# A change to a kernel

A Trainium2 kernel in raw Bass. Each change is traced through the code before it is run; then its result is given, and at the end why.

## The inputs

From the reference program:

~~~python
kernel_name = 'mk_gnn_resnorm_d2_gnn_r8_ce1a88'
~~~

The reference program's inputs, by name, type and shape:

~~~text
x: float32 [6250, 256]
src: int32 [206250]
dst: int32 [206250]
edge_attr_128: float32 [206250, 128]
edge_attr_64: float32 [206250, 64]
L0_gnn_W_message: float32 [320, 256]
L0_gnn_mlp_W0: float32 [256, 256]
L0_gnn_mlp_b0: float32 [256]
L0_gnn_mlp_W1: float32 [256, 256]
L0_gnn_mlp_b1: float32 [256]
L0_gnn_mlp_W2: float32 [256, 256]
L0_gnn_mlp_b2: float32 [256]
L0_gnn_ln_aggr_scale: float32 [256]
L0_gnn_ln_aggr_bias: float32 [256]
L0_gnn_ln_out_scale: float32 [256]
L0_gnn_ln_out_bias: float32 [256]
L1_gnn_w_W: float32 [256, 256]
L1_gnn_w_b: float32 [256]
L1_gnn_ew_W: float32 [128, 256]
L1_gnn_ew_b: float32 [256]
L1_gnn_a_W: float32 [768, 1]
L1_gnn_a_b: float32 [1]
~~~

## The kernel

This version passes the check below. Parts that the changes do not touch are left out, as marked.

~~~python
from contextlib import ExitStack
import concourse.bass as bass
from concourse import mybir
ALU = mybir.AluOpType
ACT = mybir.ActivationFunctionType
F32 = mybir.dt.float32
BF16 = mybir.dt.bfloat16
I32 = mybir.dt.int32
U32 = mybir.dt.uint32
U16 = mybir.dt.uint16
AX = mybir.AxisListType
P = 128
GC = 7
TURN = 4
L = 16
U = 2
TILES = L * U
EB = 4
SUMS = (5, 5, 5, 4, 4, 4, 4, 4)
HR = 4
SA = sum(SUMS)
NB_SUMS = len(SUMS)
# ... lines 23 to 37 left out
def build(nc, a, n_nodes, n_edges):
    z = sizes(n_nodes, n_edges)
    NT, NB, GP, RT, EP, NPM, NCH = (z[n] for n in ("tiles", "blocks", "gp", "rec_tiles", "passes", "most_passes", "chunks"))
    USED, NTA = z["used"], z["sum_tiles"]
    NH = NB + 1
    D = a["x"].shape[1]
    DE0 = a["edge64"].shape[2]
    W0 = D + DE0
    KC = D // P
    HW = D + 2
    NS = NT // L
    NGC = RT // GC
# ... lines 50 to 54 left out
    NBP = NB + NB % 2
# ... lines 56 to 60 left out
    with ExitStack() as top:
        def sb(name, shape, dt=F32, ctx=top):
            return ctx.enter_context(nc.sbuf_tensor(name, shape, dt))
        def sem(name, ctx=top):
# ... lines 65 to 73 left out
        pairs = [top.enter_context(nc.psum_tensor(f"bank{i}", [P, 1024], F32)) for i in range(4)]
        banks = [pairs[i // 2][:, i % 2 * 512:(i % 2 + 1) * 512] for i in range(8)]
        opened = sem("opened")
        def wait_alone(eng, *waits):
            waits = [(on, eng.to_reg(count)) for on, count in waits]
            eng.wait_ge(opened, 1)
            for on, count in waits:
                eng.wait_ge(on, count)
# ... lines 82 to 89 left out
        lane = sb("lane", [P, 1])
        ident = sb("ident", [P, P])
        ones = sb("ones", [P, P])
# ... lines 93 to 104 left out
        ones_bf = sb("ones_bf", [P, P], BF16)
# ... lines 106 to 109 left out
        mid = top.enter_context(ExitStack())
        hi_f = sb("hi_f", [P, NT], BF16, mid)
        key = sb("key", [P, 3, NT], BF16, mid)
        r_all = sb("r_all", [P, NT + TILES], F32, mid)
# ... lines 114 to 120 stand in the diff
            clear_after(ctx)
            dst_i = sb("dst_i", [P, NT], I32, ctx)
            hi_i = sb("hi_i", [P, NT], I32, ctx)
            low_i = sb("low_i", [P, NT], I32, ctx)
# ... lines 125 to 170 left out
            block_f = sb("block_f", [P, NPM + 1], F32, ctx)
# ... lines 172 to 187 left out
            PACK = 512 // NB
# ... lines 189 to 191 left out
            def _(sp):
                sp.dma_start(dst_g[:], a["dst_groups"]).then_inc(idx_in, 16)
                sp.dma_start(dst_i[:], a["dst"]).then_inc(idx_in, 16)
                sp.dma_start(hi_i[:], a["src"]).then_inc(idx_in, 16)
                sp.dma_start(src_i[:], a["src"][:, 0:NTA]).then_inc(idx_in, 16)
                sp.wait_ge(blank_ready, 1)
                for n in range(2):
                    sp.dma_start(recs[n * SPAN:(n + 1) * SPAN, :].rearrange("(p t) w -> p (t w)", p=P), blank[:]).then_inc(blanked, 16)
                sp.wait_ge(blanked, 2 * 16)
            @block.gpsimd
            def _(pool):
# ... lines 203 to 205 left out
                nc.gpsimd.iota(gnum_ci[:], pattern=[[1, max(NGC, NPM)]], base=0, channel_multiplier=0).then_inc(iota_done, 1)
# ... lines 207 to 210 left out
            def _(pe):
# ... lines 212 to 217 left out
                for g in range(NS):
                    pe.wait_ge(here_ready, g + 1)
                    bank, at = banks[g // PACK % 2], g % PACK * NB
# ... lines 221 to 226 left out
                nc.tensor.matmul(banks[2][:, 0:NGC], ones[0:NB, :], past[0:NB, :], start=True, stop=True).then_inc(sums_ready, 1)
            @block.scalar
            def _(act):
                for j in range(-(-NS // PACK)):
                    n = min(PACK, NS - j * PACK)
                    act.wait_ge(counted, j * PACK + n)
                    nc.scalar.copy(cnt_bc[:, j * PACK:j * PACK + n, :].rearrange("p g b -> p (g b)"),
                                   banks[j % 2][:, 0:n * NB]).then_inc(kept, 1)
            @block.vector
            def _(dve):
                done = [0]
                def link(ins):
                    done[0] += 1
                    ins.then_inc(dve_done, 1)
                    dve.wait_ge(dve_done, done[0])
# ... lines 242 to 320 left out
                link(v.tensor_scalar(done_p, gnum_c[:, 0:NPM], end_col[:, 0:1], None, ALU.is_ge))
                link(v.tensor_scalar(jumps_p, done_p, jump_col[:, 0:1], None, ALU.mult))
                v.memset(zrow[:], 0.0).then_inc(passed_ready, 1)
                link(v.memset(block_f[:, 0:1], float(NB)))
                link(v.tensor_scalar(edges_i, gnum_c[64:65, 0:NPM], float(EP + 1), None, ALU.min))
                for j, (n, c, many) in enumerate(PIECES):
                    dve.wait_ge(tables_ready, j + 1)
# ... lines 328 to 334 stand in the diff
                link(v.tensor_tensor(base_go[:, :, 1], block_f[:, 1:NPM + 1], block_f[:, 0:NPM], ALU.is_equal))
                link(v.tensor_scalar(base_go[:, :, 0], block_f[:, 1:NPM + 1], float(P), None, ALU.mult))
                for g in range(NS):
                    if g >= 2:
                        dve.wait_ge(counted, g - 1)
                    v.tensor_tensor(in_pairs(here[g % 2][:]), pairs_over(iota_b[:], L),
                                    over_pairs(hi_two[:, g * L:(g + 1) * L, :], NBP), ALU.is_equal).then_inc(here_ready, 1)
# ... lines 342 to 380 left out
                link(v.tensor_scalar(redo[:], over[:], float(NS - 1), 1.0, ALU.mult, ALU.add))
                dve.wait_ge(sums_ready, 1)
                link(v.tensor_scalar(end_col[:], cum[:, NB - 1:NB], float(TURN - 1), None, ALU.add))
                link(v.tensor_copy(turns_i[:], end_col[:]))
                link(v.tensor_scalar(turns_i[:], turns_i[:], TURN.bit_length() - 1, None, ALU.logical_shift_right))
                link(v.tensor_scalar(c_turns[:, 0:1], turns_i[:], 2, None, ALU.max))
                link(v.tensor_scalar(c_turns[:, 1:2], c_turns[:, 0:1], 1, None, ALU.subtract))
# ... lines 388 to 394 stand in the diff
            w_msg = sb("w_msg", [P, KC + 1, D], F32, ctx)
            w_mlp = sb("w_mlp", [P, 3, KC, D], F32, ctx)
            b_mlp = sb("b_mlp", [P, 2, KC], F32, ctx)
            b_out = sb("b_out", [1, D], F32, ctx)
            w_node = sb("w_node", [P, KC, D], F32, ctx)
            rows = sb("rows", [P, SA, W0], F32, ctx)
            row["a_edge"], row["ew_b"] = rows[:, 0, 0:D], rows[:, 1, 0:D]
            hot = [sb(f"hot{u}", [P, max(SUMS), P], F32, ctx) for u in range(HR)]
            picked = [sb(f"picked{j}", [P, max(SUMS)], I32, ctx) for j in range(NB_SUMS)]
            rel = sb("rel", [P, SA], F32, ctx)
            base_cur = sb("base_cur", [P, 1], F32, ctx)
            go = sb("go", [P, 1], F32, ctx)
            feats = sb("feats", [P, 2 * EB * P], F32, ctx)
            unused = sb("unused", [P, EB, D + 2], BF16, ctx)
# ... lines 409 to 415 left out
            hb = sb("hb", [P, TILES, NBP], BF16, ctx)
# ... lines 417 to 433 left out
            rstd = sb("rstd", [P, 1], F32, ctx)
            std = sb("std", [P, 1], F32, ctx)
            spare = sb("spare", [P, 1], F32, ctx)
            eps = [sb(f"eps{n}", [P, 1], F32, ctx) for n in range(3)]
            h_t = sb("h_t", [P, KC, P], F32, ctx)
            x1_cur = u_n
            x1_t = h_t
            tab = sb("tab", [P, HW], F32, ctx)
            p_cur = sb("p_cur", [P, 1], F32, ctx)
            w_in = sem("w_in", ctx)
            consts = sem("consts", ctx)
            dve_done = sem("dve_done2", ctx)
            f_in = [sem(f"f_in{k}", ctx) for k in range(2)]
            x_in = [sem(f"x_in{j}", ctx) for j in range(NB_SUMS)]
            e_in = [sem(f"e_in{j}", ctx) for j in range(NB_SUMS)]
# ... lines 449 to 455 stand in the diff
            block = ctx.enter_context(nc.Block())
            TR, TRI = banks[6][:, 0:(KC + 1) * P], banks[6][:, (KC + 1) * P:(KC + 1) * P + NB * U]
            ND, YT = banks[7][:, 0:D], banks[7][:, D:2 * D]
            SORT, TURNED, S_PS = banks[4][:, 0:3 * N2], banks[4][0:N2, 3 * N2:3 * N2 + P], banks[5][:, 0:W0]
            assert 3 * N2 + P <= 512
            Y0, LOG0, SUM0 = 2 * EB, EB, NB_SUMS
            STARTS = [sum(SUMS[:j]) for j in range(NB_SUMS)]
            BATCH = [j for j, n in enumerate(SUMS) for _ in range(n)]
            FIRST, LAST = 3, 30
            SUM_AT = [FIRST + s * (LAST - FIRST + 1) // SA for s in range(SA)]
# ... lines 466 to 471 stand in the diff
            def edges_at(eng, p):
                return eng.value_load(edges_i[:, bass.ds(p, 1)], min_val=0, max_val=EP + 1)
            @block.sync
            def _(sp):
                def load(dst, src):
                    sp.dma_start(dst, src).then_inc(w_in, 16)
                load(w_edge[:, 0:D], a["ew_W"])
                for n, name in enumerate(("a_tgt", "a_nbr", "a_edge")):
                    load(row[name], a["a_W"][n:n + 1, :].to_broadcast([P, D]))
                for name in ("w_b", "ew_b", "aggr_scale", "aggr_bias", "out_scale", "out_bias"):
                    load(row[name], a[name].to_broadcast([P, D]))
                load(ab_col[:], a["a_b"].to_broadcast([P, 1]))
                for c in range(KC):
                    load(w_msg[:, c, :], a["W_message"][c * P:(c + 1) * P, :])
                    load(w_node[:, c, :], a["w_W"][c * P:(c + 1) * P, :])
                    for n in range(3):
                        load(w_mlp[:, n, c, :], a[f"mlp_W{n}"][c * P:(c + 1) * P, :])
                load(w_msg[0:DE0, KC, :], a["W_message"][D:D + DE0, :])
                for n in range(2):
                    load(b_mlp[:, n, :], a[f"mlp_b{n}"])
                load(b_out[:], a["mlp_b2"])
                def load_x(p):
                    sp.wait_ge(nx["x1"], p)
                    d = block_at(sp, p)
                    sp.dma_start(x_blk[:], a["x"][bass.ds(d * P, P), :]).then_inc(nx["x"], 16)
                n = count_of(sp)
                with sp.Fori(0, n) as p:
                    load_x(p)
                    e = edges_at(sp, p)
                    t0 = tile_at(sp, p)
                    for c in range(TILES // EB):
                        sp.wait_ge(o["y_ready"], p * TILES + (c * EB - EB + Y0))
                        sp.dma_start(feats[:, c % 2 * EB * P:(c % 2 + 1) * EB * P],
                                     a["edge128"][:, bass.ds(e * (TILES * P) + c * EB * P, EB * P)]).then_inc(f_in[c % 2], 16)
                        j, at = c, STARTS[c]
# ... lines 507 to 513 stand in the diff
                p_ = nc.gpsimd
                def write(p, u):
                    wait_alone(pool, (o["rows_ready"], p * U + (u + 1)), (o["at_ready"], p * U + (u + 1)), (rows_out, p * (U * 16) + u * 16))
                    pool.indirect_dma_start(out=recs, out_offset=bass.IndirectOffsetOnAxis(ap=at_now[u][0:N2, :].bitcast(U32), axis=0),
                                            in_=out_rows[u][0:N2, :], in_offset=None).then_inc(rows_out, 16)
                def gathers(p, *batches):
                    for j in batches:
                        wait_alone(pool, (o["picked_ready"], p * NB_SUMS + (j + 1)), (o["summed"], p * NB_SUMS + (j + 1)))
                        for s in range(SUMS[j]):
                            pool.indirect_dma_start(
# ... lines 524 to 529 stand in the diff
                with pool.Fori(0, n) as p:
                    gathers(p, 0)
                    write(p, 0)
                    gathers(p, 1, 2)
                    write(p, 1)
                    gathers(p, 3, 4, 5, 6, 7)
                for m in range(2):
                    for u in range(U):
                        write(n + m, u)
                pool.wait_ge(rows_out, n * (U * 16) + 2 * U * 16)
# ... lines 540 to 557 stand in the diff
                            continue
                        j = BATCH[s]
                        if s == 0:
                            pe.wait_ge(nx["s"], p + 1)
# ... lines 562 to 566 left out
                        ins = mm(S_PS, hot[j % HR][:, s - STARTS[j], :], rows[:, s, :], start=(s == 0), stop=(s == SA - 1),
                                 skip_group_check=True)
                        if s == STARTS[j] + SUMS[j] - 1:
                            ins.then_inc(o["summed"], 1)
                def triangle(p):
                    pe.wait_ge(o["tot_ready"], p + 1)
                    pe.wait_ge(o["tri_kept"], p)
# ... lines 574 to 577 left out
                def sort(w, u, tiles):
# ... lines 579 to 583 left out
                    for t in tiles:
                        at = u * L + t
# ... lines 586 to 589 left out
                def turn_rows(w, u):
                    pe.wait_ge(o["packed"], w * U + (u + 1))
                    for n in range(3):
                        ins = mm(TURNED, sorted_bf[:, n, :], ident_bf[:], start=(n == 0), stop=(n == 2), skip_group_check=True)
                    ins.then_inc(o["turned"], 1)
                def turn_s(d):
                    pe.wait_ge(nx["s"], d + 1)
                    for c in range(KC):
                        nc.tensor.transpose(TR[:, c * P:(c + 1) * P], s_cur[:, c * P:(c + 1) * P], ident[:])
# ... lines 599 to 604 stand in the diff
                       stop=True).then_inc(nx["agg"], 1)
                def turn(out, src, done):
                    for c in range(KC):
                        ins = nc.tensor.transpose(out[:, c * P:(c + 1) * P], src(c), ident[:])
                    ins.then_inc(nx[done], 1)
                def layer(n, before):
                    def fn(d):
                        pe.wait_ge(nx[before], d + 1)
                        for m in range(KC):
                            out = YT[:, m * P:(m + 1) * P]
                            for c in range(KC):
                                mm(out, w_mlp[:, n, c, m * P:(m + 1) * P], h_t[:, c, :], start=(c == 0), stop=False)
                            ins = mm(out, ident[:], h_t[:, m, :], start=False, stop=True)
                        ins.then_inc(nx[f"y{n}"], 1)
                    return fn
                def turn_h0(d):
                    pe.wait_ge(nx["h0"], d + 1)
                    turn(TR, lambda c: u_n[:, c * P:(c + 1) * P], "h0ps")
                def back(d):
                    pe.wait_ge(nx["res1"], d + 1)
                    for c in range(KC):
                        mm(ND[:, 0:D], h_t[:, c, :], w_mlp[:, 2, c, :], start=(c == 0), stop=False, skip_group_check=True)
                    for c in range(KC):
                        mm(ND[:, c * P:(c + 1) * P], h_t[:, c, :], ident[:], start=False, stop=False, skip_group_check=True)
                    mm(ND[:, 0:D], ones[0:1, :], b_out[:], start=False, stop=True, skip_group_check=True).then_inc(nx["back"], 1)
                def turn_x1(d):
                    pe.wait_ge(nx["x1"], d + 1)
                    turn(YT, lambda c: x1_cur[:, c * P:(c + 1) * P], "x1ps")
                def hidden(d):
                    pe.wait_ge(nx["x1t"], d + 1)
                    for c in range(KC):
                        ins = mm(ND[:, 0:D], x1_t[:, c, :], w_node[:, c, :], start=(c == 0), stop=(c == KC - 1))
                    ins.then_inc(nx["hid"], 1)
                node = {3: turn_s, 6: messages, 12: turn_h0, 15: layer(0, "h0t"), 18: layer(1, "res0"), 21: back, 28: turn_x1, 31: hidden}
                def body(p):
                    for kk in range(TILES):
                        edge(p, kk)
                        add_rows(p, kk)
                        for u, first in enumerate((4, 13)):
                            if first <= kk < first + 4:
# ... lines 645 to 657 stand in the diff
                for u in range(U):
                    sort(n, u, tuple(range(L)))
                    turn_rows(n, u)
                for kk in sorted(node):
                    node[kk](n)
# ... lines 663 to 674 stand in the diff
                    for u in range(U):
                        ins = s.copy(hb[:, u * L:(u + 1) * L, 0:NB], hf[:, u::U, 1:L + 1].rearrange("p b t -> p t b"))
                    ins.then_inc(o["hb_ready"], 1)
                def keep_triangle(p):
                    act.wait_ge(o["tri_ready"], p + 1)
                    for u in range(U):
                        ins = s.copy(hf[:, u::U, 0], TRI[:, u * NB:(u + 1) * NB])
                    ins.then_inc(o["tri_kept"], 1)
                def pack(w, u):
                    act.wait_ge(o["sorted"], w * U + (u + 1))
                    s.copy(sorted_bf[:].rearrange("p n c -> p (n c)"), SORT).then_inc(o["packed"], 1)
                def keep_rows(w, u):
                    act.wait_ge(o["turned"], w * U + (u + 1))
                    act.wait_ge(rows_out, w * (U * 16) + (u + 1) * 16)
                    s.copy(out_rows[u][0:N2, :], TURNED).then_inc(o["rows_ready"], 1)
                def take_s(d):
                    act.wait_ge(nx["sps"], d + 1)
                    s.copy(s_t[:, 0:KC * P], TR[:, 0:KC * P])
                    s.copy(s_t[0:DE0, KC * P:(KC + 1) * P], TR[0:DE0, KC * P:(KC + 1) * P]).then_inc(nx["st"], 1)
                def take_h0(d):
                    act.wait_ge(nx["h0ps"], d + 1)
                    s.copy(h_t[:].rearrange("p c n -> p (c n)"), TR[:, 0:KC * P]).then_inc(nx["h0t"], 1)
                def take_x1(d):
                    act.wait_ge(nx["x1ps"], d + 1)
                    s.copy(x1_t[:].rearrange("p c n -> p (c n)"), YT).then_inc(nx["x1t"], 1)
# ... lines 700 to 706 stand in the diff
                def deviation(*norms):
                    def fn(d):
                        for n in norms:
# ... lines 710 to 732 stand in the diff
                    body(p)
# ... lines 734 to 742 stand in the diff
                done = [0]
                def link(ins):
                    done[0] += 1
# ... lines 746 to 752 stand in the diff
                link(v.memset(keep[:], 1.0))
# ... lines 754 to 762 stand in the diff
                dve.wait_ge(w_in, W_LOADS * 16)
                link(v.tensor_tensor_reduce(junk, w_edge[:, 0:D], row["a_edge"], 1.0, 0.0, ALU.mult, ALU.add,
                                            w_edge[:, D:D + 1]))
# ... lines 766 to 768 left out
                link(v.tensor_copy(b_edge[:, 0:D], row["ew_b"]))
                link(v.tensor_tensor_reduce(junk, row["ew_b"], row["a_edge"], 1.0, 0.0, ALU.mult, ALU.add,
                                            b_edge[:, D:D + 1]))
                link(v.tensor_scalar(w_edge[:, D:D + 1], w_edge[:, D:D + 1], SLOPE, None, ALU.mult))
# ... lines 773 to 778 stand in the diff
                    v.tensor_tensor(hf[:, :, 1:L + 1].rearrange("p (b u) t -> p b u t", u=U),
                                    hi_f[:, bass.ds(at, TILES)].rearrange("p (u t) -> p u t", u=U).unsqueeze(1).to_broadcast([P, NB, U, L]),
                                    iota_bt[:].rearrange("p b (u t) -> p b u t", u=U), ALU.is_equal).then_inc(o["hf_ready"], 1)
                def totals(p, n):
# ... lines 783 to 786 left out
                    else:
                        wait_alone(dve, (o["folded"], p * 2 + n))
                        low, high = fold[:, :, 0:wide], fold[:, :, wide:2 * wide]
                    v.tensor_tensor(fold[:, :, 0:wide], low, high, ALU.add).then_inc(o["folded" if n < 2 else "tot_ready"], 1)
                SCANS = tuple(NB * U * n // 4 for n in range(5))
                def scan(p, n):
                    if n == 0:
                        wait_alone(dve, (o["tri_kept"], p + 1))
                    flat, piece = "p b t -> p (b t)", slice(SCANS[n], SCANS[n + 1])
# ... lines 796 to 816 left out
                def rank_pairs(p):
                    wait_alone(dve, (o["ranked"], p * 2 + 1))
                    v.tensor_copy(rank_two[:], rank[:].unsqueeze(2).to_broadcast([P, TILES, 2])).then_inc(o["ranked"], 1)
                SLOT_TILES = TILES // 4
                def slots(p, n):
# ... lines 822 to 824 left out
                    v.tensor_tensor(in_pairs(slot[:, tiles, :]), pairs_over(one_up[:], SLOT_TILES), over_pairs(rank_two[:, tiles, :], P),
                                    ALU.is_equal).then_inc(o["slot_ready"], 1)
                def key_pairs(p, at):
                    v.tensor_copy(key_two[:], key[:, :, bass.ds(at, TILES)].unsqueeze(3).to_broadcast([P, 3, TILES, 2])
                                  ).then_inc(o["keys_ready"], 1)
                def tag_keys(p, n):
                    if n == 0:
                        wait_alone(dve, (o["keys_ready"], p + 1), (o["hb_ready"], p + 1), (o["sorted"], p * U + U))
# ... lines 833 to 835 left out
                def split_logits(w, at):
                    wait_alone(dve, (o["logit_ready"], w * TILES + LOG0))
                    v.tensor_tensor(r_rest[:], r_cur[:], r_cur[:].bitcast(BF16)[:, 1::2], ALU.subtract).then_inc(o["parts_ready"], 1)
                    v.tensor_copy(r_all[:, bass.ds(at, TILES)], r_cur[:])
                    v.tensor_copy(r_two[:, 0, :, :], upper(r_cur))
                    wait_alone(dve, (o["parts_ready"], w * 2 + 1))
                    v.tensor_copy(r_two[:, 1, :, :], upper(r_rest))
                    v.tensor_tensor(r_two[:, 2, :, :], r_rest[:].unsqueeze(2).to_broadcast([P, TILES, 2]), upper(r_rest), ALU.subtract
                                    ).then_inc(o["parts_ready"], 1)
                    wait_alone(dve, (o["parts_ready"], w * 2 + 2))
# ... lines 846 to 849 left out
                def place(w, u, e):
                    dve.wait_ge(rows_out, w * (U * 16) + (u + 1) * 16)
                    v.tensor_copy(at_now[u][:], at_all[:, bass.ds(e * U + u, 1)]).then_inc(o["at_ready"], 1)
                def edge(p, kk):
                    dve.wait_ge(o["y_ready"], p * TILES + (kk + 1 + Y0))
                    v.scalar_tensor_tensor(unused[:, kk % EB, :], banks[kk % EB][:, 0:D + 2], 0.0, a_relu[:], ALU.max, ALU.mult,
                                           accum_out=r_cur[:, kk:kk + 1]).then_inc(o["logit_ready"], 1)
                def pick(p, j, tile):
                    if not isinstance(p, int):
                        dve.wait_ge(o["summed"], p * NB_SUMS + (j + 1))
                    v.tensor_copy(picked[j][:, 0:SUMS[j]], src_i[:, bass.ds(tile + STARTS[j], SUMS[j])]).then_inc(o["picked_ready"], 1)
                def base_of(p):
                    v.tensor_copy(base_cur[:], base_go[:, bass.ds(p, 1), 0]).then_inc(o["base_ready"], 1)
                def local(p, tile):
                    wait_alone(dve, (o["base_ready"], p + 1))
                    v.tensor_scalar(rel[:], dst_f[:, bass.ds(tile, SA)], base_cur[:, 0:1], None, ALU.subtract
                                    ).then_inc(o["rel_ready"], 1)
                    wait_alone(dve, (o["rel_ready"], p + 1))
                def go_on(p):
                    v.tensor_copy(go[:], base_go[:, bass.ds(p, 1), 1]).then_inc(o["go_ready"], 1)
                def one_hot(p, j):
# ... lines 871 to 873 left out
                    at = STARTS[j]
                    v.tensor_tensor(hot[j % HR][:, 0:SUMS[j], :], iota[:].unsqueeze(1).to_broadcast(shape),
                                    rel[:, at:at + SUMS[j]].unsqueeze(2).to_broadcast(shape), ALU.is_equal).then_inc(o["hot_ready"], 1)
                def take_sums(p):
                    dve.wait_ge(o["summed"], p * NB_SUMS + (NB_SUMS + SUM0))
                    dve.wait_ge(nx["sps"], p + 1)
                    wait_alone(dve, (o["go_ready"], p + 1))
                    v.scalar_tensor_tensor(s_cur[:], s_cur[:], go[:, 0:1], S_PS, ALU.mult, ALU.add).then_inc(nx["s"], 1)
                NDV = 16
                count = [0]
                def step(d, ins):
                    count[0] += 1
                    ins.then_inc(nx["dve"], 1)
                    wait_alone(dve, (nx["dve"], d * NDV + count[0]))
                def measure(d):
                    step(d, v.bn_stats(stats[:], u2[:]))
                    v.bn_aggr(mv[:], stats[:]).then_inc(nx["var"], 1)
                def scaled(d, n):
                    dve.wait_ge(nx["std"], d * 3 + n + 1)
                    step(d, v.reciprocal(rstd[:], std[:]))
                def add_x(d):
                    dve.wait_ge(nx["agg"], d + 1)
# ... lines 896 to 898 left out
                def first_norm(d):
                    scaled(d, 0)
                    step(d, v.scalar_tensor_tensor(u2[:], u2[:], mv[:, 0:1], row["aggr_scale"], ALU.subtract, ALU.mult))
                    dve.wait_ge(nx["x1_out"], d * 16)
                    v.scalar_tensor_tensor(u_n[:], u2[:], rstd[:, 0:1], row["aggr_bias"], ALU.mult, ALU.add).then_inc(nx["h0"], 1)
                def residual(n):
                    def fn(d):
                        dve.wait_ge(nx[f"y{n}"], d + 1)
                        for m in range(KC):
                            ins = v.scalar_tensor_tensor(h_t[:, m, :], YT[:, m * P:(m + 1) * P], b_mlp[:, n, m:m + 1], h_t[:, m, :],
                                                         ALU.add, ALU.max)
                        ins.then_inc(nx[f"res{n}"], 1)
                    return fn
                def out_sum(d):
                    dve.wait_ge(nx["back"], d + 1)
                    step(d, v.tensor_tensor(u2[:], ND[:, 0:D], x_blk[:], ALU.add))
                    measure(d)
                def out_norm(d):
                    scaled(d, 1)
                    step(d, v.scalar_tensor_tensor(u2[:], u2[:], mv[:, 0:1], row["out_scale"], ALU.subtract, ALU.mult))
                    step(d, v.scalar_tensor_tensor(u2[:], u2[:], rstd[:, 0:1], row["out_bias"], ALU.mult, ALU.add))
                    step(d, v.tensor_tensor(u2[:], u2[:], x_blk[:], ALU.add))
# ... lines 921 to 927 stand in the diff
                    dve.wait_ge(nx["tab_out"], d * 16)
                    step(d, v.tensor_tensor(u2[:], ND[:, 0:D], row["w_b"], ALU.add))
                    step(d, v.scalar_tensor_tensor(tab[:, 0:D], u2[:], SLOPE, u2[:], ALU.mult, ALU.max))
                    step(d, v.tensor_tensor_reduce(u2[:], tab[:, 0:D], row["a_nbr"], 1.0, 0.0, ALU.mult, ALU.add,
                                                   tab[:, D:D + 1]))
# ... lines 933 to 940 stand in the diff
                def body(p, e, tile):
                    at = e * TILES
# ... lines 943 to 948 stand in the diff
                            find(p, at)
                        if 5 <= kk < 8:
                            totals(p, kk - 5)
# ... lines 952 to 980 left out
                        if kk == 26:
                            one_hot(p + 1, 0)
                        if kk == 28:
# ... lines 984 to 989 stand in the diff
                dve.sem_inc(o["slot_ready"], 4)
                dve.sem_inc(nx["s"], 1)
                for u in range(U):
# ... lines 993 to 1001 left out
                with dve.Fori(0, n) as p:
                    e = edges_at(dve, p)
                    tile = tile_at(dve, p + 1)
                    count[0] = 0
                    body(p, e, tile)
                e = edges_at(dve, n)
                split_logits(n, e * TILES)
                for m in range(3):
                    tag_logits(n, m)
# ... lines 1011 to 1018 stand in the diff
            hb = sb("hb_again", [P, L, NB], BF16, ctx)
            hf = sb("hf_again", [P, NB, L + 1], F32, ctx)
            keep = sb("keep_again", [P, NB, L + 1], BF16, ctx)
# ... lines 1022 to 1053 left out
            def _(dve):
# ... lines 1055 to 1059 left out
                def group(g):
                    count = [0]
                    def step(ins):
                        count[0] += 1
                        ins.then_inc(step_done, 1)
                        wait_alone(dve, (step_done, g * NG_STEPS + count[0]))
                    flat = "p b t -> p (b t)"
# ... lines 1067 to 1070 left out
                    v.tensor_copy(hb[:], hf[:, :, 1:L + 1].rearrange("p b t -> p t b")).then_inc(found, 1)
# ... lines 1072 to 1085 left out
                def again(q):
                    wait_alone(dve, (sorted_ready, q + 1))
                    v.tensor_tensor(slot[:], iota_one[:].unsqueeze(1).to_broadcast([P, L, P]),
                                    rank[:].unsqueeze(2).to_broadcast([P, L, P]), ALU.is_equal).then_inc(slot_ready, 1)
                    wait_alone(dve, (slot_ready, q * 2 + 1))
                    v.tensor_scalar(rank[:], rank[:], -float(P), None, ALU.add).then_inc(slot_ready, 1)
# ... lines 1092 to 1096 left out
            def _(pe):
                mm = nc.tensor.matmul
# ... lines 1099 to 1112 left out
            def _(act):
                s = nc.scalar
                def again(q):
                    act.wait_ge(sorted_ready, q + 2)
                    act.wait_ge(sent, q + 1)
                    s.copy(out_rows[0:N2, :], SORT).then_inc(rows_ready, 1)
                redone(act, lambda g: None, again)
            @block.gpsimd
            def _(pool):
                p = nc.gpsimd
                def group(g):
                    lo = pool.value_load(q_start[0:1, bass.ds(g, 1)], min_val=0, max_val=NS * (L + 1))
                    p.tensor_copy(rel[:], at_rel[:, bass.ds(g, 1)]).then_inc(place_step, 1)
                    p.tensor_copy(rem[:], left[:, bass.ds(g, 1)]).then_inc(place_step, 1)
# ... lines 1127 to 1153 left out
        with ExitStack() as ctx:
# ... lines 1155 to 1184 left out
            logit_ready = sems("lg_ready")
            x_ready = sems("x_ready")
            turned = sems("turned")
# ... lines 1188 to 1196 left out
            def back(i, u, n):
                return (i, u - n) if u >= n else (i - 1, u - n + TURN)
            def wait_group(eng, sems, i, u, n=0, step=(1, 1)):
                i, u = back(i, u, n)
                eng.wait_ge(sems[u], i * step[0] + step[1])
# ... lines 1202 to 1211 left out
            def block_of(eng, i, u):
                at = i.with_bounds(min_val=0, max_val=NGC // TURN - 1) if not isinstance(i, int) else i
                return eng.value_load(c_block[0:1, bass.ds(at * TURN + u, 1)], min_val=0, max_val=NB)
            def tile0(i, u):
                at = i.with_bounds(min_val=0, max_val=NGC // TURN - 1) if not isinstance(i, int) else i
                return at * (TURN * GC) + u * GC
            @block.sync
            def _(sp):
# ... lines 1220 to 1222 left out
                sp.dma_start(x1_all[:], x1_rows[0:NB * P, :].rearrange("(b p) w -> p b w", p=P)).then_inc(x1_in, 16)
                sp.wait_ge(decoded, 4)
                n = sp.value_load(c_turns[0:1, 0:1], min_val=2, max_val=NGC // TURN)
                with sp.Fori(0, n) as i:
                    for u in range(TURN):
                        sp.wait_ge(nbr_in[u], i * (GC * 16))
                        sp.dma_start(nbr_idx[u][:], nbr_all[:, bass.ds(tile0(i, u), GC)]).then_inc(idx_in[u], 16)
                sp.wait_ge(x1_in, 16)
# ... lines 1231 to 1242 left out
            def _(pe):
                mm = nc.tensor.matmul
                def row(i, u):
                    wait_group(pe, max_steps, i, u, step=DIAG)
                    mm(M_PS[u % 2][:, 0:P], ones[:], m_diag[u % 2][:], start=True, stop=True).then_inc(m_row[u], 1)
                def turn(i, u, first):
# ... lines 1249 to 1253 left out
                    ins.then_inc(turned[u], 1)
# ... lines 1255 to 1280 left out
            def _(act):
                s = nc.scalar
                def place_logits(i, u):
                    wait_group(act, logit_ready, i, u)
# ... lines 1285 to 1307 left out
            def _(dve):
# ... lines 1309 to 1312 left out
                for j, (n, c, many) in enumerate(CHUNKS):
                    dve.wait_ge(flipped, j + 1)
                    v.tensor_copy((code_i, r_at)[n][:, c * P:(c + many) * P], banks[j % 8][:, 0:many * P]).then_inc(split, 1)
# ... lines 1316 to 1328 left out
                def logits(i, u):
                    dve.wait_ge(nbr_in[u], (i + 1) * (GC * 16))
                    v.tensor_tensor(logit[u][:], r_at[:, bass.ds(tile0(i, u), GC)],
                                    nbr[:, u * GC:(u + 1) * GC, D], ALU.add).then_inc(logit_ready[u], 1)
                def maximum(i, u, first):
                    wait_group(dve, turned, i, u)
# ... lines 1335 to 1343 left out
                    v.tensor_tensor(m_rest[u][:], m_new[u][:], p_here, ALU.subtract).then_inc(max_steps[u], 1)
                    wait_group(dve, max_steps, i, u, step=REST)
                    v.tensor_scalar(m_diag[u % 2][:], ident[:], m_rest[u][:, 0:1], None, ALU.mult).then_inc(max_steps[u], 1)
                def below(i, u):
                    wait_group(dve, m_row, i, u)
                    group = w[:, u * GC:(u + 1) * GC, :]
                    v.tensor_tensor(group, group, M_PS[u % 2][:, 0:P].unsqueeze(1).to_broadcast([P, GC, P]),
                                    ALU.subtract).then_inc(below_ready[u], 1)
# ... lines 1352 to 1359 left out
                def step(i, u, first, ends):
                    early = isinstance(i, int)
# ... lines 1362 to 1371 left out
        with ExitStack() as ctx:
# ... lines 1373 to 1375 left out
            std = sb("std_f", [P, NB], F32, ctx)
            rstd = sb("rstd_f", [P, NB], F32, ctx)
# ... lines 1378 to 1396 left out
            def _(sp):
                for c, (b0, b1) in enumerate(SPANS):
                    sp.wait_ge(res_ready, c + 1)
# ... lines 1400 to 1403 left out
                    if b1 == NB:
                        sp.dma_start(a["out"][(NB - 1) * P:n_nodes, :], o_all[0:LAST, NB - 1, 0:D]).then_inc(out_done, 16)
                sp.wait_ge(out_done, (len(SPANS) + (1 if SPANS[-1][1] - SPANS[-1][0] > 1 else 0)) * 16)
# ... lines 1407 to 1412 left out
            def _(act):
# ... lines 1414 to 1419 left out
                def deviation(c):
                    b0, b1 = SPANS[c]
                    act.wait_ge(var_ready, c + 1)
                    s.activation(std[:, b0:b1], mv[:, b0:b1, 1], ACT.Sqrt, bias=eps[:, 0:1]).then_inc(std_ready, 1)
# ... lines 1424 to 1438 left out
            def _(dve):
# ... lines 1440 to 1454 left out
                def shifts(c):
                    b0, b1 = SPANS[c]
                    dve.wait_ge(std_ready, c + 1)
                    v.reciprocal(rstd[:, b0:b1], std[:, b0:b1]).then_inc(rstd_ready, 1)
# ... lines 1459 to 1483 left out
    ins = dict(
        x=np.pad(f["x"], ((0, none + P - n_nodes), (0, 0))),
        src=lanes(f["src"]),
        dst=lanes(f["dst"]),
        dst_groups=tiles.reshape(P, z["gp"], P),
        edge64=np.ascontiguousarray(e64.reshape(z["sum_tiles"], P, -1).transpose(1, 0, 2)),
# ... lines 1490 to 1504 left out
        ins[n] = f[f"L0_gnn_ln_{n}"].reshape(1, -1)
# ... lines 1506 to 1519 left out
~~~

## The check

Each version is built for the chip and then run in the instruction-level simulator with its race detector on. The run must end, and the outputs must be finite and agree with the reference within bounds. A version can fail by a data race, a semaphore race, a deadlock, NaN or inf, wrong values, a read of memory that it has not written, or a refusal by the build. The simulator fills memory that was never written with NaN and refuses most reads of bytes that still belong to an earlier tile.

## Change 1, to the kernel above

~~~diff
--- before.py
+++ after.py
@@ -114,7 +114,7 @@
         early = top.enter_context(ExitStack())
         dst_f = sb("dst_f", [P, NTA], F32, early)
         src_i = sb("src_i", [P, NTA], I32, early)
-        pass_tab = sb("pass_tab", [P, NPM + 1], I32, early)
+        pass_tab = sb("pass_tab", [P, NPM + 2], I32, early)
         block_i, tile_i, edges_i = pass_tab[0:1, :], pass_tab[32:33, 0:NPM], pass_tab[64:65, 0:NPM]
         base_go = sb("base_go", [P, NPM, 2], BF16, early)
         with ExitStack() as ctx:
@@ -328,7 +328,8 @@
                     out = block_f[:, c + 1:c + 1 + many] if n == 0 else jumps_p[:, c:c + many]
                     v.tensor_copy(out, banks[4 + j % 4][:, 0:many]).then_inc(tables_kept, 1)
                 dve.wait_ge(tables_kept, len(PIECES))
-                link(v.tensor_copy(block_i, block_f[0:1, :]))
+                link(v.memset(block_i[:, 0:1], NB))
+                link(v.tensor_copy(block_i[:, 1:NPM + 2], block_f[0:1, :]))
                 link(v.scalar_tensor_tensor(jumps_p, gnum_c[:, 0:NPM], float(SA), jumps_p, ALU.mult, ALU.add))
                 link(v.tensor_scalar(jumps_p, jumps_p, begin[:, 0:1], float(USED), ALU.add, ALU.min))
                 link(v.tensor_copy(tile_i, jumps_p[32:33, :]))
@@ -388,7 +389,7 @@
                 link(v.tensor_copy(c_block[:], banks[2][:, 0:NGC]))
         with ExitStack() as ctx:
             w_edge = sb("w_edge", [P, D + 2], F32, ctx)
-            b_edge = sb("b_edge", [P, D + 2], F32, ctx)
+            b_parts = sb("b_parts", [P, D + 2], BF16, ctx)
             row = {n: sb(f"row_{n}", [P, D], F32, ctx)[:] for n in
                    ("a_tgt", "a_nbr", "w_b", "aggr_scale", "aggr_bias", "out_scale", "out_bias")}
             ab_col = sb("ab_col", [P, 1], F32, ctx)
@@ -449,7 +450,7 @@
             o = {n: sem(n, ctx) for n in (
                 "y_ready", "logit_ready", "hf_ready", "hb_ready", "tri_ready", "tri_kept", "scanned", "masked", "ranked",
                 "slot_ready", "tagged_ready", "sorted", "rows_ready", "at_ready", "summed", "hot_ready",
-                "picked_ready", "tot_ready", "base_ready", "rel_ready", "go_ready", "keys_ready", "folded", "packed", "turned", "parts_ready", "seeded", "primed")}
+                "picked_ready", "tot_ready", "base_ready", "rel_ready", "go_ready", "keys_ready", "folded", "packed", "turned", "parts_ready")}
             rows_out = sem("rows_out", ctx)
             nx = {n: sem("n_" + n, ctx) for n in (
                 "x", "s", "sps", "st", "agg", "h0", "h0ps", "h0t", "y0", "y1", "res0", "res1", "back", "x1", "x1ps", "x1t", "hid", "tab", "tab_out", "x1_out", "dve", "p", "var", "std")}
@@ -466,6 +467,8 @@
             def count_of(eng):
                 return eng.value_load(passes[0:1, 0:1], min_val=EP, max_val=NPM - 1)
             def block_at(eng, p):
+                return eng.value_load(block_i[:, bass.ds(p + 1, 1)], min_val=0, max_val=NB)
+            def block_before(eng, p):
                 return eng.value_load(block_i[:, bass.ds(p, 1)], min_val=0, max_val=NB)
             def tile_at(eng, p):
                 return eng.value_load(tile_i[:, bass.ds(p, 1)], min_val=0, max_val=USED)
@@ -507,7 +510,7 @@
                         sp.wait_ge(o["summed"], p * NB_SUMS + (j + 1))
                         sp.dma_start(rows[:, at:at + SUMS[j], D:W0], a["edge64"][:, bass.ds(t0 + at, SUMS[j]), :]).then_inc(e_in[j], 16)
                 load_x(n)
-                wait_alone(sp, (nx["tab_out"], n * 16 + 16))
+                wait_alone(sp, (nx["tab_out"], n * 16 + 32))
             W_LOADS = 1 + 3 + 6 + 1 + KC * 5 + 1 + 3
             @block.gpsimd
             def _(pool):
@@ -524,6 +527,8 @@
                                 out=rows[:, STARTS[j] + s, 0:D], out_offset=None, in_=a["x"],
                                 in_offset=bass.IndirectOffsetOnAxis(ap=picked[j][:, s:s + 1].bitcast(U32), axis=0),
                             ).then_inc(x_in[j], 16)
+                p_.memset(tagged[:], 0.0)
+                p_.memset(hb[:], 0.0).then_inc(consts, 1)
                 for u in range(U):
                     p_.memset(out_rows[u][:], 0.0).then_inc(o["rows_ready"], 1)
                 n = count_of(pool)
@@ -540,18 +545,18 @@
             @block.tensor
             def _(pe):
                 pe.wait_ge(w_in, W_LOADS * 16)
-                pe.wait_ge(consts, 1)
+                pe.wait_ge(consts, 2)
                 mm = nc.tensor.matmul
                 def edge(p, kk):
                     c = kk // EB
                     if kk % EB == 0:
                         pe.wait_ge(f_in[c % 2], p * (TILES // EB // 2 * 16) + (c // 2 + 1) * 16)
                     if kk % 2 == 0:
-                        pe.wait_ge(o["seeded"], p * TILES + (kk + 2))
+                        pe.wait_ge(o["logit_ready"], p * TILES + (kk - EB + 2 + LOG0))
                     y = banks[kk % EB][:, 0:D + 2]
                     f0 = kk % (2 * EB)
-                    mm(y, feats[:, f0 * P:(f0 + 1) * P], w_edge[:], start=False, stop=True, skip_group_check=True
-                       ).then_inc(o["y_ready"], 1)
+                    mm(y, feats[:, f0 * P:(f0 + 1) * P], w_edge[:], start=True, stop=False)
+                    mm(y, ones_bf[:], b_parts[:], start=False, stop=True).then_inc(o["y_ready"], 1)
                 def add_rows(p, kk):
                     for s in range(SA):
                         if SUM_AT[s] != kk:
@@ -599,6 +604,7 @@
                     nc.tensor.transpose(TR[0:DE0, KC * P:(KC + 1) * P], s_cur[:, D:W0], ident[:]).then_inc(nx["sps"], 1)
                 def messages(d):
                     pe.wait_ge(nx["st"], d + 1)
+                    pe.wait_ge(nx["tab"], d + 1)
                     for c in range(KC):
                         mm(ND[:, 0:D], s_t[:, c * P:(c + 1) * P], w_msg[:, c, :], start=(c == 0), stop=False)
                     mm(ND[:, 0:D], s_t[0:DE0, KC * P:(KC + 1) * P], w_msg[0:DE0, KC, :], start=False,
@@ -645,13 +651,13 @@
                                 sort(p, u, tuple(range((kk - first) * 4, (kk - first) * 4 + 4)))
                         if kk in (10, 19):
                             turn_rows(p, (10, 19).index(kk))
+                        if kk == 12:
+                            pe.wait_ge(o["tri_kept"], p + 1)
                         if kk in node:
                             node[kk](p)
                         if kk == 9:
                             triangle(p)
-                for b in range(EB):
-                    ins = mm(banks[b][:, 0:D + 2], ones[:], w_edge[:], start=True, stop=True)
-                ins.then_inc(o["primed"], 1)
+                mm(ND[:, 0:D], ones[:], w_node[:, 0, :], start=True, stop=True).then_inc(nx["hid"], 1)
                 n = count_of(pe)
                 with pe.Fori(0, n) as p:
                     body(p)
@@ -663,12 +669,8 @@
             @block.scalar
             def _(act):
                 act.wait_ge(w_in, W_LOADS * 16)
-                act.wait_ge(consts, 1)
+                act.wait_ge(consts, 2)
                 s = nc.scalar
-                AHEAD = 2
-                def seed(p, kk):
-                    act.wait_ge(o["logit_ready"], p * TILES + (kk - EB + 1 + LOG0))
-                    s.copy(banks[kk % EB][:, 0:D + 2], b_edge[:]).then_inc(o["seeded"], 1)
                 def narrow(p):
                     act.wait_ge(o["hf_ready"], p + 1)
                     act.wait_ge(o["tagged_ready"], p + 1)
@@ -700,7 +702,7 @@
                     at = block_at(act, d)
                     act.dma_start(x1_rows[bass.ds(at * P, P), :], x1_cur[:]).then_inc(nx["x1_out"], 16)
                 def take_p(d):
-                    at = block_at(act, d)
+                    at = block_before(act, d)
                     act.wait_ge(nx["tab"], d + 1)
                     act.dma_start(nodetab[bass.ds(at * P, P), :], tab[:]).then_inc(nx["tab_out"], 16)
                     s.activation(p_all[:, bass.ds(at, 1)], p_cur[:], ACT.Identity, bias=ab_col[:, 0:1]).then_inc(nx["p"], 1)
@@ -710,23 +712,21 @@
                             act.wait_ge(nx["var"], d * 3 + n + 1)
                             s.activation(std[:], mv[:, 1:2], ACT.Sqrt, bias=eps[n][:, 0:1]).then_inc(nx["std"], 1)
                     return fn
-                node = {4: take_s, 8: deviation(0), 13: take_h0, 23: deviation(1), 25: deviation(2), 29: take_x1, 31: take_p}
+                node = {4: take_s, 8: deviation(0), 13: take_h0, 23: deviation(1), 25: deviation(2), 29: take_x1}
                 def body(p):
                     for kk in range(TILES):
-                        seed(p, kk + AHEAD)
                         if kk in (8, 17):
                             pack(p, (8, 17).index(kk))
                         if kk in (11, 20):
                             keep_rows(p, (11, 20).index(kk))
                         if kk == 10:
                             keep_triangle(p)
+                        if kk == 5:
+                            take_p(p)
                         if kk in node:
                             node[kk](p)
                         if kk == 6:
                             narrow(p)
-                act.wait_ge(o["primed"], 1)
-                for kk in range(AHEAD):
-                    seed(0, kk)
                 n = count_of(act)
                 with act.Fori(0, n) as p:
                     s.activation(spare[:], eps[0][:], ACT.Sqrt)
@@ -734,9 +734,11 @@
                 for u in range(U):
                     pack(n, u)
                     keep_rows(n, u)
+                take_p(n)
                 for kk in sorted(node):
                     node[kk](n)
-                wait_alone(act, (nx["p"], n + 1), (nx["x1_out"], n * 16 + 16))
+                take_p(n + 1)
+                wait_alone(act, (nx["p"], n + 2), (nx["x1_out"], n * 16 + 16))
             @block.vector
             def _(dve):
                 v = nc.vector
@@ -746,7 +748,9 @@
                     ins.then_inc(dve_done, 1)
                     dve.wait_ge(dve_done, done[0])
                 flat = "p t n -> p (t n)"
-                junk = hot[0][:].rearrange(flat)[:, 0:D]
+                junk, part_f = hot[0][:].rearrange(flat)[:, 0:D], hot[0][:].rearrange(flat)[:, 0:D + 2]
+                b_edge = hot[1][:].rearrange(flat)[:, 0:D + 2]
+                part_bf = unused[:, 0, :]
                 link(v.memset(tab[:], 1.0))
                 for n, e in enumerate((LN_EPS, LN_EPS, RES_EPS)):
                     link(v.memset(eps[n][:], e))
@@ -754,9 +758,7 @@
                 link(v.memset(keep[:, :, 0:1], 0.0))
                 link(v.tensor_copy(iota_bt[:], iota_b[:, 0:NB].unsqueeze(2).to_broadcast([P, NB, TILES])))
                 link(v.memset(slot[:], 0.0))
-                link(v.memset(tagged[:], 0.0))
                 link(v.memset(hf[:], 0.0))
-                link(v.memset(hb[:], 0.0))
                 link(v.memset(r_cur[:], 0.0))
                 link(v.memset(r_rest[:], 0.0))
                 link(v.memset(s_cur[:], 0.0))
@@ -773,6 +775,13 @@
                 link(v.tensor_scalar(b_edge[:, D:D + 1], b_edge[:, D:D + 1], SLOPE, None, ALU.mult))
                 for t in (w_edge, b_edge):
                     link(v.tensor_scalar(t[:, D + 1:D + 2], t[:, D:D + 1], -1.0, None, ALU.mult))
+                link(v.memset(b_parts[:], 0.0))
+                for n in range(3):
+                    link(v.tensor_copy(part_bf, b_edge))
+                    link(v.tensor_copy(part_f, part_bf))
+                    link(v.tensor_tensor(b_edge, b_edge, part_f, ALU.subtract))
+                    link(v.tensor_scalar(rstd[:], lane[:, 0:1], float(n), None, ALU.is_equal))
+                    link(v.scalar_tensor_tensor(b_parts[:], part_f, rstd[:, 0:1], b_parts[:], ALU.mult, ALU.add))
                 v.memset(rstd[:], 0.0).then_inc(consts, 1)
                 def find(p, at):
                     dve.wait_ge(o["tri_ready"], p)
@@ -921,7 +930,7 @@
                     measure(d)
                 def last_norm(d):
                     scaled(d, 2)
-                    dve.wait_ge(nx["p"], d)
+                    dve.wait_ge(nx["p"], d + 1)
                     v.tensor_scalar(x1_cur[:], u2[:], mv[:, 0:1], rstd[:, 0:1], ALU.subtract, ALU.mult).then_inc(nx["x1"], 1)
                 def table(d):
                     dve.wait_ge(nx["hid"], d + 1)
@@ -933,8 +942,7 @@
                     step(d, v.tensor_tensor_reduce(u2[:], tab[:, 0:D], row["a_tgt"], 1.0, 0.0, ALU.mult, ALU.add,
                                                    p_cur[:]))
                     v.memset(stats[:], 0.0).then_inc(nx["tab"], 1)
-                    assert count[0] == NDV, count[0]
-                node = {6: add_x, 9: first_norm, 15: residual(0), 18: residual(1), 21: out_sum, 23: out_norm, 25: last_norm, 31: table}
+                node = {6: add_x, 9: first_norm, 15: residual(0), 18: residual(1), 21: out_sum, 23: out_norm, 25: last_norm}
                 SUM_KK = [SUM_AT[s] for s in STARTS]
                 pick_at = {(SUM_KK[j + 1] + 1 if j + 1 < NB_SUMS else TILES - 1): j for j in range(NB_SUMS)}
                 hot_at = {SUM_KK[j - 2] + 1: j for j in range(2, NB_SUMS)}
@@ -943,6 +951,8 @@
                     split_logits(p, at)
                     for kk in range(TILES):
                         edge(p, kk)
+                        if kk == 1:
+                            table(p)
                         if kk < 3:
                             tag_logits(p, kk)
                         if kk == 4:
@@ -984,6 +994,7 @@
                             one_hot(p + 1, 1)
                         if kk == 30:
                             take_sums(p)
+                dve.wait_ge(consts, 2)
                 dve.sem_inc(o["y_ready"], Y0)
                 dve.sem_inc(o["logit_ready"], LOG0)
                 dve.sem_inc(o["summed"], SUM0)
@@ -1011,8 +1022,11 @@
                 for u in range(U):
                     place(n, u, e)
                 count[0] = 0
+                table(n)
                 for kk in sorted(node):
                     node[kk](n)
+                count[0] = 0
+                table(n + 1)
         early.close()
         with ExitStack() as ctx:
             clear_after(ctx)
~~~

### Trace

1. Hunks in order.
 - `pass_tab` gains a column. `block_i[0]` gets a memset of `NB`, and `block_f` is copied to `block_i[1:NPM+2]`.
 - `b_edge` (F32) becomes `b_parts` (BF16).
 - Semaphores `seeded` and `primed` go.
 - `block_at` reads index p+1; the new `block_before` reads index p.
 - SP's last wait on `tab_out` becomes `n*16+32`.
 - GpSimd clears `tagged` and `hb` and increments `consts`; PE and ACT wait for 2, and DVE gains the same wait.
 - The edge product becomes two matmuls into banks 0-3.
 - `messages` waits on `tab`; kk 12 waits on `tri_kept`; a priming matmul into bank 7 replaces the primed banks.
 - ACT loses `seed`; `take_p` moves to kk 5, with a tail call for n and one for n+1.
 - DVE splits `b_edge` into three parts in `hot[0]`, `hot[1]` and `unused`.
 - `last_norm` waits for `p` at d+1; `table` moves to kk 1, with two tail calls; the `NDV` assert goes.

2. Block indices. `block_i[i+1] = block_f[i]`, so `block_at(p) = block_f[p]`, as before. `block_before(0)` is the memset `NB`, `block_before(1) = block_f[0] = NB`, and `block_before(2) = block_f[1]`. `table(p)` treats the product of `hidden(p-1)`, whose x came from `block_at(p-1) = block_f[p-1]`, so the addresses agree. The last call reads `block_i[n+1]`; n is at most NPM-1, so the index is at most NPM in NPM+2 columns. The copy is NPM+1 wide on both sides, and both writes are linked.

3. Bias parts. Does the sum over partitions give the bias once? Each trip rounds `b_edge` to bf16, widens it into `part_f`, subtracts it, and adds it to `b_parts` only where `lane == n`. Rows 0, 1 and 2 hold the three parts and the rest are zero; with `ones_bf` as stationary operand each output row gets their sum, about 24 bits. `junk` and `part_f` share `hot[0]` while `b_edge` sits in `hot[1]`: 258 columns if D is 256, below the 5*128 available. Each instruction is linked, and the first printed `one_hot` call comes later on the same queue. The writer of `ones_bf` lies in lines left out; `lane` likewise.

4. Edge accumulation. The first matmul has `start=True`, the second `start=False`, same bank, nothing between them on PE. The Trainium skill's PSUM page says the first clears the bank's written bits and a later one adds where set, so the bias is added. Each of banks 0-3 holds only one y. Both the removed ACT seed and its wait disappear together.

5. Bank reuse. PE waits at even kk for `logit_ready >= p*32 + kk + 2`. At p=0, kk=0 it needs 2 and kk=2 needs 4, met by `LOG0`=4. At kk=4 it needs 6: edges 0 and 1 read, so banks 0 and 1 are free. At p=1, kk=0 it needs 34: edges 0 to 29 read, the last users of banks 0 and 1 being 28 and 29. At kk=30, 32p+32 means edges up to 27, and banks 2 and 3 last held 26 and 27. `y_ready` is on the second matmul, so `feats` reuse also stays covered.

6. `consts`. Increments are one on GpSimd and one on DVE; value 2 needs both. GpSimd signals only on the `hb` memset: does that cover `tagged`? Each Q7 is FIFO and an instruction completes only after all eight cores have, so each core has finished its share of `tagged` first. ACT, PE and DVE wait for 2 before their uses in the loop.

7. `hid`, `tab` and bank 7. The priming matmul makes `hid`=1. `table(p)` waits for p+1: priming plus `hidden(0..p-1)`. It reads ND while PE may be ahead; the next bank 7 write is `messages(p)` at kk 6, now behind `tab >= p+1`, placed on the memset after the stepped reads. `table(0)` sees finite column sums and writes block `NB`. `hidden(p)` follows the `x1t` wait, so ACT's read of YT is over.

8. Buffers of `table`. `tab` is rewritten after `tab_out >= d*16`, all earlier stores. `p_cur` is rewritten by `table(p)`; `last_norm(p-1)` has waited for `p >= p`, that is `take_p(0..p-1)` completed. `u2`: `last_norm(p-1)` reads it before the chain x1, x1ps, x1t, hid that `table(p)` awaits. `stats`: its memset precedes `tab`, `messages` and `agg`, so `add_x` comes after it.

9. Step counts. `table` has 4 steps, `first_norm` 2, `out_sum` 2, `out_norm` 5, `last_norm` 1: 14 printed. The removed assert demanded 16, and moving `table` within a pass leaves that total. In the tail, `table(n)` plus the nodes complete pass n, then the reset and `table(n+1)` wait from (n+1)*16+1. Consistent.

10. Cycles. ACT at kk 5 waits for DVE's kk 1 `table`, which needs PE only through kk 1 of the pass and the previous `hidden`. PE at kk 6 needs `st` (ACT kk 4) and `tab`. PE at kk 12 needs `keep_triangle` at ACT kk 10; ahead of that ACT needs `sorted` (PE kk 7), `var` (PE kk 6 through DVE) and `tri_ready` (PE kk 9). Every edge points backwards. `last_norm` at kk 25 needs ACT kk 5. No cycle.

11. Orders that the seeds gave silently. PE at even kk used to know that ACT had finished trip kk-2. Which accesses leaned on that? `turn_h0` writes bank 6 while ACT may read TRI: the new `tri_kept` wait closes it. `turn_rows(p,1)` overwrites TURNED after `keep_rows(p,0)`: it waits on `packed` from ACT kk 17, later in ACT's FIFO. `sort(p+1,0)` after `keep_rows(p,1)`: `hidden` waited on ACT's kk 29 copy. `sort(p,1)` at kk 13 writes bank 4 beside the `keep_rows(p,0)` read at ACT kk 11: the old seed 13 was issued before that `keep_rows`, so it never gave this order; the waits of `sort` are left out, and the diff takes nothing from this place. `take_h0` against the next `turn_s` is closed by `h0t`. `hb` rewritten by `narrow` waits on `tagged_ready`, and the next rewrite of `hf` comes behind DVE's wait on `hb_ready`.

12. Tail. DVE ends with n+2 `tab` increments; PE supplies `hid` n+2 through `hidden(n)`. ACT runs `take_p(n)` and `take_p(n+1)`, giving `p` = n+2 and `tab_out` = (n+2)*16 = n*16+32, exactly what ACT and SP wait for.

13. Weighing. Space shrinks, since `b_parts` is half of `b_edge`. The riskiest new access is DVE's delayed read of ND in bank 7 across the pass boundary; `pe.wait_ge(nx["tab"], d + 1)` in `messages` closes it. The second risk, bank 6 at kk 12, is closed by the `tri_kept` wait. No fault was found in the printed lines; what remains is the unseen waits of `sort`. The forecast is a pass.

Verdict before the run: it passes the check (chance of passing: 86 in 100).

### Result

The version passed the check.

## Why change 1 passed

A near version failed with a data race:

~~~text
PsumBankConflict: PSUM bank conflict (core 0): PE WRITE(bank3) and the earlier Activation READ(bank3) both use PSUM bank 6, partitions 0-31, and nothing orders them: the earlier instruction is Activation instruction #23 and engine PE is only synchronized with Activation instructions through #20.
Prior Instruction I-3464 : ACT TensorCopy out=[dt.bfloat16@hf_set+17:[[1666, 128], [34, 49]]] in=[dt.float32@bank3_set+433:[[1024, 128], [1, 49]]]  update:S[tri_kept]++1
[cut]
~~~

From that version to this one (the hunks that bear on the fault; 5 others are left out):

~~~diff
--- before.py
+++ after.py
@@ -653,4 +652,6 @@
                         if kk in (10, 19):
                             turn_rows(p, (10, 19).index(kk))
+                        if kk == 12:
+                            pe.wait_ge(o["tri_kept"], p + 1)
                         if kk in node:
                             node[kk](p)
~~~

The place where this could most easily have broken is bank 6 at PE trip 12. `turn_h0` writes `TR` there, while `keep_triangle` on ACT reads `TRI`, other columns of the same bank. `turn_h0` waits only on `nx["h0"]`. That chain reaches back to `deviation(0)` at ACT trip 8, before `keep_triangle` at trip 10.

The old kernel ordered the pair through the seeds. PE at kk 12 waited for `seeded` at p*32+14, so for seed 13. ACT issued that at the start of trip 11, after the `keep_triangle` copies. The change removes the seeds and adds `pe.wait_ge(o["tri_kept"], p + 1)` under `if kk == 12:`.

The near version lacks this wait; five other hunks between the two are not printed. Its message names the second `TRI` copy, which updates `tri_kept`, as Activation #23, with PE synchronized only through #20. The PE write is not named; it is likely `turn_h0`, the first write to bank 6 after `triangle`.

The rule comes from the message: two engines on one bank and partitions need an order. The Trainium skill's PSUM page says the same per bank and quadrant, disjoint columns included, and that hardware raises `PSUM_COLLISION`. No run on a chip is shown for either version.

Bank 7 is ordered by the `tab` wait in `messages`, but other printed waits order it too. In the loop the `logit_ready` wait at PE trip 6 needs edge 3 of the pass, which DVE issues after `table`. In the tail `st` comes from `take_s`, which ACT runs after `take_p(n)` has waited on `tab`. Removing the `tab` wait was not run.

The trace in hindsight. The forecast was right. Step 11 decided it: it asked which orders the seeds had given silently, and closed bank 6 with "the new `tri_kept` wait closes it". The near run confirms that this risk was real, though step 13 ranked it second, behind bank 7. 

Left-out lines carried step 11's doubt about the waits of `sort` beside `keep_rows`, and step 3's writers of `ones_bf` and `lane`. Step 9's 14 steps recount correctly as printed; the remaining 2 would lie in left-out lines of `add_x`. The pass settles these for the simulator's checks only, with nothing about a chip.

To carry over. When a change removes a producer whose semaphore another engine waited on often, list every PSUM bank the two engines share and find, for each access of one engine after an access of the other in the same quadrant, reads included, what still orders it, even where the columns differ.
